# A change to a kernel

A Trainium2 kernel in raw Bass. Each change is traced through the code before it is run; then its result is given, and at the end why.

## The inputs

From the reference program:

~~~python
kernel_name = 'mk_flamingo_gated_d1_seqx_r2_f97a8c'
~~~

The reference program's inputs, by name, type and shape:

~~~text
x: float32 [2, 1024, 2048]
ctx_4096: float32 [2, 2048, 2048]
g_xattn: float32 [1]
g_ffn: float32 [1]
L0_xattn_x1_scale: float32 [1]
L0_xattn_x1_zp: float32 [1]
L0_xattn_x2_scale: float32 [1]
L0_xattn_x2_zp: float32 [1]
L0_ffn_kernel: bool [2048, 2048]
L0_ffn_scale: float32 []
~~~

## The kernel

This version passes the check below.

~~~python
from contextlib import ExitStack
import concourse.bass as bass
from concourse import mybir
def gated_quant_ffn_kernel(nc, x, ctx_in, g_attn, g_ffn, x1_scale, x1_zp, x2_scale, x2_zp, kw, kw_scale, out):
    F32, BF16, F16, F8, U8 = (mybir.dt.float32, mybir.dt.bfloat16, mybir.dt.float16,
                              mybir.dt.float8e4, mybir.dt.uint8)
    ALU, ACT = mybir.AluOpType, mybir.ActivationFunctionType
    AX = mybir.AxisListType
    B, S, D = x.shape
    K = ctx_in.shape[1]
    P = 128
    MT = S // P
    KT = K // P
    W = 512
    NC = D // W
    UK = W // P
    GK = 2
    NG = KT // GK
    EXC = round(D * 0.8)
    INH = -4.0
    EPS = 1e-5
    HS = 1024.0
    MAGIC = 1.5 * 2.0 ** 23
    QMAX = 255.0
    x_t = x.rearrange("b (m p) n -> b m p n", p=P)
    out_t = out.rearrange("b (m p) n -> b m p n", p=P)
    ctx_t = ctx_in.rearrange("b (t p) n -> b p t n", p=P)
    kw_t = kw.rearrange("(t p) n -> p t n", p=P)
    st = ExitStack()
    with st:
        def sb(name, shape, dt):
            return st.enter_context(nc.sbuf_tensor(name, shape, dt))
        def pb(name, shape, dt):
            return st.enter_context(nc.psum_tensor(name, shape, dt))
        def sem(name):
            return st.enter_context(nc.semaphore(name))
        X = sb("X", [P, MT, D], F32)
        A1T = sb("A1T", [P, KT, MT, P], BF16)
        A2 = sb("A2", [P, 2, KT, W], BF16)
        KW = sb("KW", [P, KT, D], F8)
        XT = sb("XT", [P, 2, NC, 2, UK, P], F16)
        stage = sb("stage", [P, 4, GK, W], F32)
        uf = sb("uf", [P, 2, W], F32)
        a1 = sb("a1", [P, 2, W], BF16)
        xn = sb("xn", [P, W], F32)
        hl = sb("hl", [P, 2, 2, W], F16)
        uw = XT[:, :, :, :, :, :].rearrange("p a c h t q -> p (a c h t q)").bitcast(F32)\
            .rearrange("p (a n) -> p a n", n=D)
        aw = [uf[:, :, :].rearrange("p a n -> p (a n)").bitcast(BF16),
              hl[:, :, :, :].rearrange("p a h n -> p (a h n)").bitcast(BF16)]
        acc = sb("acc", [P, GK, W], F16)
        sums = [acc[:, :, :],
                xn[:, :].bitcast(F16).rearrange("p (a n) -> p a n", a=GK)]
        ones = sb("ones", [P, P], F16)
        bn = sb("bn", [P, 2, NC, 6], F32)
        mv1 = sb("mv1", [P, 2, 2], F32)
        mv2 = sb("mv2", [P, 2, 2], F32)
        w1 = sb("w1", [P, 2, 4], F32)
        w2 = sb("w2", [P, 2, 4], F32)
        rs1 = sb("rs1", [P, 2, NC], F32)
        rsum = sb("rsum", [P, 1], F32)
        beta = sb("beta", [P, MT], F32)
        par = sb("par", [P, 32], F32)
        ksc = sb("ksc", [P, 1], F32)
        gate_t = sb("gate_t", [P, 1], F32)
        pcon = sb("pcon", [P, 4], F32)
        CONSTS = 6
        Y = [pb(f"Y{i}", [P, W], F32) for i in range(4)]
        corr = pb("corr", [P, NC, W], F32)
        kw_u8 = KW[:, :, :].bitcast(U8)
        KH = KT // 2
        far = KW[:, :, :].rearrange("p t n -> p (t n)").bitcast(F32)\
            .rearrange("p (s a n) -> p s a n", a=GK, n=W)
        NEAR, FAR = 4, 8
        def staged(g):
            return far[:, g - NEAR] if NEAR <= g < NEAR + FAR else stage[:, g % NEAR]
        (S1, S2, Z1, Z2, GA, GF, KS, R1, R2, C1, C2, D1, D2, N1, N2, TA, TF, AL, AD1, AD2, AK,
         AF) = range(22)
        def pc(i):
            return par[:, i:i + 1]
        scale_in = sem("scale_in")
        gain_in = sem("gain_in")
        x_first = [sem(f"x_first{m}") for m in range(MT)]
        x_next = [sem(f"x_next{i}") for i in range(2)]
        ctx_arrived = [sem(f"ctx_arrived{i}") for i in range(4)]
        far_arrived = [sem(f"far_arrived{i}") for i in range(FAR)]
        kw_in = [sem(f"kw_in{i}") for i in range(2)]
        out_stored = [sem(f"out_stored{i}") for i in range(2)]
        const_ready = sem("const_ready")
        const_step = sem("const_step")
        tanh_ready = sem("tanh_ready")
        par_step = sem("par_step")
        recip_ready = sem("recip_ready")
        center_ready = sem("center_ready")
        par_ready = sem("par_ready")
        kw_ready = sem("kw_ready")
        c_scaled = sem("c_scaled")
        c_rounded = sem("c_rounded")
        a2_ready = sem("a2_ready")
        first_sums = sem("first_sums")
        acc_ready = sem("acc_ready")
        acc_zeroed = sem("acc_zeroed")
        corr_raw = sem("corr_raw")
        corr_ready = sem("corr_ready")
        bn1_parts = sem("bn1_parts")
        var1_ready = sem("var1_ready")
        w1_ready = sem("w1_ready")
        u_scaled = sem("u_scaled")
        u_rounded = sem("u_rounded")
        a1_ready = sem("a1_ready")
        a1_turned = [sem(f"a1_turned{i}") for i in range(2)]
        rsum_ready = sem("rsum_ready")
        beta_ready = sem("beta_ready")
        bn2_parts = sem("bn2_parts")
        var2_ready = sem("var2_ready")
        w2_ready = sem("w2_ready")
        hi_ready = sem("hi_ready")
        xn_ready = sem("xn_ready")
        lo_ready = sem("lo_ready")
        xt_turned = [sem(f"xt_turned{i}") for i in range(2)]
        y_ready = sem("y_ready")
        pre_ready = sem("pre_ready")
        y_taken = sem("y_taken")
        pool_step = sem("pool_step")
        block = st.enter_context(nc.Block())
        half = MT // 2
        first_groups = [(0, 0), (0, 1), (1, 0), (0, 2), (1, 1), (1, 2), (0, 3), (1, 3), (0, 4), (0, 5), (0, 6),
                        (0, 7), (1, 4), (1, 5), (1, 6), (1, 7)]
        def g1(b, c, m):
            if b == 0 and c < 2:
                return first_groups.index((c, m))
            return b * 2 * MT * NC + c * MT + m
        def g2(b, m, q):
            return (2 * b + 1) * MT * NC + NC * m + q
        def a2_users_done(C):
            b, c = divmod(C, NC)
            return g1(b, c, MT - 1) + 1
        def units(L, q=0):
            return L if isinstance(L, int) and L < MT else L * NC + (q - MT * (NC - 1))
        def a1_turns(L, q=0):
            if isinstance(L, int) and L < MT:
                return 16 * (L // 2)
            return L * (8 * NC) + (16 * (q // 2) - 8 * NC * MT + 8 * MT)
        def xt_turns(b, T, q):
            return T * (8 * NC) + (8 * NC * MT * b + 16 * (q // 2))
        PRE_SPANS = [{2: (0, 3), 3: (3, 4)}, {1: (0, 2), 2: (2, 3), 3: (3, 4)}]
        PRES = [MT * len(spans) for spans in PRE_SPANS]
        LO, HI = 2, MT - 2
        def kw_factor(t):
            return 1.0 if (t + 1) * P <= EXC else INH if t * P >= EXC else ksc[:, :]
        def slots(eng, slot):
            for m in range(LO):
                slot(m, m)
            with eng.Fori(0, (HI - LO) // 2) as i:
                m = i * 2 + LO
                slot(m, LO)
                slot(m + 1, LO + 1)
            for m in range(HI, MT):
                slot(m, m)
        @block.sync
        def _(sp):
            def load_x(m):
                sp.dma_start(X[:, m, :], x_t[0, m]).then_inc(x_first[m], 16)
            def load_ctx(g, j=None):
                C, jj = divmod(g, NG)
                b, c = divmod(C, NC)
                if g >= NEAR + FAR:
                    sp.wait_ge(a2_ready, g - 3 if g >= 2 * NEAR + FAR else g - NEAR - FAR + 1)
                arrived = far_arrived[g - NEAR] if NEAR <= g < NEAR + FAR else ctx_arrived[g % NEAR]
                sp.dma_start(staged(g), ctx_t[b, :, jj * GK:(jj + 1) * GK, c * W:(c + 1) * W])\
                    .then_inc(arrived, 16)
            def load_kw(h):
                sp.wait_ge(a2_ready, NEAR + FAR)
                sp.dma_start(kw_u8[:, h * KH:(h + 1) * KH, :], kw_t[:, h * KH:(h + 1) * KH, :])\
                    .then_inc(kw_in[h], 16)
            def turn_tile(L):
                sp.wait_ge(a1_ready, units(L) + 1)
                sp.dma_start_transpose(A1T[:, :, L, :], aw[L % 2]).then_inc(a1_turned[L % 2], 16)
            def turn_a1(L, m, q):
                sp.wait_ge(a1_ready, units(L, q) + 1)
                sp.dma_start_transpose(A1T[:, q * UK:(q + 1) * UK, m, :], a1[:, q % 2])\
                    .then_inc(a1_turned[q % 2], 16)
            def turn_hl(b, T, q, p):
                if q == 0 and (not isinstance(T, int) or b or T >= 2):
                    sp.wait_ge(y_ready, T * NC + (g2(b, 0, 0) - NC) if not isinstance(T, int) or T >= 2
                               else g2(b - 1, MT - 2 + T, NC - 1) + 1)
                sp.wait_ge(lo_ready, T * NC + (b * MT * NC + q + 1))
                sp.dma_start_transpose(XT[:, p, q].rearrange("p h t c -> p (h t) c"),
                                       hl[:, q % 2].rearrange("p h n -> p (h n)"))\
                    .then_inc(xt_turned[q % 2], 16)
            load_x(0)
            sp.wait_ge(scale_in, 16 * 4)
            load_x(1)
            for i, t in ((GA, g_attn), (GF, g_ffn), (KS, kw_scale)):
                sp.dma_start(pc(i), t.rearrange("(a b) -> a b", a=1).broadcast_to([P, 1])).then_inc(gain_in, 16)
            for g in range(4, 8):
                load_ctx(g)
            turn_tile(0)
            load_ctx(8)
            load_ctx(9)
            load_x(2)
            load_ctx(10)
            load_ctx(11)
            turn_tile(1)
            load_ctx(12)
            load_ctx(13)
            load_x(3)
            load_ctx(14)
            load_ctx(15)
            load_x(4)
            turn_tile(2)
            load_x(5)
            turn_tile(3)
            load_x(6)
            turn_tile(4)
            load_x(7)
            for g in range(16, 20):
                load_ctx(g)
            turn_tile(5)
            load_kw(0)
            turn_tile(6)
            load_kw(1)
            turn_tile(7)
            for g in range(20, 4 * NG + 4):
                load_ctx(g)
            for q in range(NC):
                turn_hl(0, 0, q, 0)
            def store_out(b, m, par_):
                sp.wait_ge(y_taken, g2(b, m, NC - 1) + 1)
                sp.dma_start(out_t[b, m], X[:, m, :]).then_inc(out_stored[par_], 16)
            def stored(b, m, p):
                return 16 * (b * half) + 8 * (m - p + 2)
            def load_next(m, p):
                sp.wait_ge(out_stored[p], stored(0, m, p))
                sp.dma_start(X[:, m, :], x_t[1, m]).then_inc(x_next[p], 16)
            def turn_steps(b, m, s, q):
                if s < MT - 1:
                    if q == 0:
                        turn_hl(b, m + 1, 0, (s + 1) % 2)
                    if q < NC - 1:
                        turn_hl(b, m + 1, q + 1, (s + 1) % 2)
            def slot0(m, s):
                for q in range(NC):
                    turn_steps(0, m, s, q)
                    if s < LO:
                        load_ctx(4 * NG + NC * (s + 1) + q)
                    elif s < HI and q < 2:
                        load_ctx(5 * NG + NC + 2 * (s - LO) + q)
                    if s >= 1 and q == 0:
                        store_out(0, m - 1, (s - 1) % 2)
                    if s >= 1 and q == 1:
                        load_next(m - 1, (s - 1) % 2)
                    if s >= 2:
                        turn_a1(m + (MT - 2), m - 2, q)
            for m in range(MT):
                slot0(m, m)
            store_out(0, MT - 1, 1)
            turn_a1(2 * MT - 2, MT - 2, 0)
            turn_a1(2 * MT - 2, MT - 2, 1)
            load_next(MT - 1, 1)
            turn_a1(2 * MT - 2, MT - 2, 2)
            turn_a1(2 * MT - 2, MT - 2, 3)
            for q in range(NC):
                turn_a1(2 * MT - 1, MT - 1, q)
            for g in range(6 * NG + 4, 8 * NG):
                load_ctx(g)
            for q in range(NC):
                turn_hl(1, 0, q, 0)
            def slot1(m, s):
                for q in range(NC):
                    turn_steps(1, m, s, q)
                    if s >= 1 and q == 0:
                        p = (s - 1) % 2
                        sp.wait_ge(out_stored[p], stored(1, m - 3, p))
                        store_out(1, m - 1, p)
            for m in range(MT):
                slot1(m, m)
            sp.wait_ge(out_stored[1], stored(1, MT - 3, 1))
            for q, cols in ((NC - 2, slice(0, D - W)), (NC - 1, slice(D - W, D))):
                sp.wait_ge(y_taken, g2(1, MT - 1, q) + 1)
                sp.dma_start(out_t[1, MT - 1, :, cols], X[:, MT - 1, cols]).then_inc(out_stored[1], 16)
            sp.wait_ge(out_stored[0], 16 * MT)
            sp.wait_ge(out_stored[1], 16 * (MT + 1))
        @block.gpsimd
        def _(pool):
            nc.gpsimd.memset(ones[:, :], 1.0).then_inc(const_ready, 1)
            for i, v in enumerate((EPS, -0.5, HS, -HS)):
                nc.gpsimd.memset(pcon[:, i:i + 1], v).then_inc(const_ready, 1)
            nc.gpsimd.memset(ksc[:, :], 1.0).then_inc(const_step, 1)
            pool.wait_ge(const_step, 1)
            nc.gpsimd.affine_select(out=ksc[:, :], in_=ksc[:, :], compare_op=ALU.is_ge, fill=INH,
                                    base=EXC % P - 1, pattern=[[0, 1]], channel_multiplier=-1)\
                .then_inc(const_ready, 1)
            pool.wait_ge(const_ready, CONSTS)
            pool.wait_ge(recip_ready, 1)
            gt = nc.gpsimd.tensor_tensor
            def rstd1(L, p):
                pool.wait_ge(var1_ready, L + 1)
                if not isinstance(L, int) or L:
                    pool.wait_ge(w1_ready, L)
                w = w1[:, p]
                gt(w[:, 0:1], mv1[:, p, 1:2], pcon[:, 0:1], ALU.add).then_inc(pool_step, 1)
                yield
                gt(w[:, 1:2], w[:, 0:1], pcon[:, 1:2], ALU.pow).then_inc(pool_step, 1)
                yield
                if not isinstance(L, int) or L >= 2:
                    pool.wait_ge(u_scaled, units(L - 2, 3 if not isinstance(L, int) or L >= MT + 2 else 0) + 1)
                gt(w[:, 2:3], w[:, 1:2], pc(R1), ALU.mult).then_inc(pool_step, 1)
                yield
                gt(w[:, 0:1], w[:, 2:3], mv1[:, p, 0:1], ALU.mult).then_inc(pool_step, 1)
                yield
                gt(w[:, 3:4], pc(Z1), w[:, 0:1], ALU.subtract).then_inc(w1_ready, 1)
            def rstd2(T, p):
                pool.wait_ge(var2_ready, T + 1)
                if not isinstance(T, int) or T:
                    pool.wait_ge(w2_ready, T)
                w = w2[:, p]
                gt(w[:, 0:1], mv2[:, p, 1:2], pcon[:, 0:1], ALU.add).then_inc(pool_step, 1)
                yield
                gt(w[:, 1:2], w[:, 0:1], pcon[:, 1:2], ALU.pow).then_inc(pool_step, 1)
                yield
                if not isinstance(T, int) or T >= 2:
                    pool.wait_ge(hi_ready, T * NC - NC)
                    pool.wait_ge(lo_ready, T * NC - NC)
                gt(w[:, 2:3], w[:, 1:2], pcon[:, 2:3], ALU.mult).then_inc(pool_step, 1)
                yield
                gt(w[:, 0:1], w[:, 1:2], pcon[:, 3:4], ALU.mult).then_inc(pool_step, 1)
                yield
                gt(w[:, 3:4], w[:, 0:1], mv2[:, p, 0:1], ALU.mult).then_inc(w2_ready, 1)
            def run(base, gen, n0):
                k = n0
                for _ in gen:
                    k += 1
                    pool.wait_ge(pool_step, base + k)
            def summed(*js):
                for c, j in js:
                    if j == 1:
                        if c >= 2:
                            pool.wait_ge(corr_raw, c - 1)
                    else:
                        pool.wait_ge(first_sums, c * (NG - 1) + j - 1)
                    pool.wait_ge(a2_ready, c * NG + j + 1)
                    left = sums[c % 2] if j > 1 else A2[:, c % 2, 0:GK, :]
                    gt(sums[c % 2], left, A2[:, c % 2, j * GK:(j + 1) * GK, :], ALU.add).then_inc(first_sums, 1)
            todo = [(c, j) for c in range(NC) for j in range(1, NG)]
            run(0, rstd1(0, 0), 0)
            for L in range(1, MT):
                summed(*todo[2 * L - 2:2 * L])
                run(4 * L, rstd1(L, L % 2), 0)
            summed(*todo[2 * MT - 2:])
            for T in range(2):
                run(4 * (MT + T), rstd2(T, T), 0)
            at = 4 * (MT + 2)
            def slot0(m, s):
                base = m * 8 + (at if s == 0 else at - 4 - 4 * (s - HI if s > HI else 0))
                if s < HI:
                    run(base, rstd2(m + 2, s % 2), 0)
                if s >= 1:
                    run(base, rstd1(m + (MT - 1), (s - 1) % 2), 4 if s < HI else 0)
            slots(nc.gpsimd, slot0)
            at += 4 * (HI + MT - 1)
            run(at, rstd1(2 * MT - 1, 1), 0)
            at += 4
            for T in range(2):
                run(at + 4 * T, rstd2(MT + T, T), 0)
            at += 8
            with nc.gpsimd.Fori(0, HI // 2) as i:
                for p in range(2):
                    run(i * 8 + at, rstd2(i * 2 + (MT + 2 + p), p), 4 * p)
        @block.scalar
        def _(act):
            for i, t in ((S1, x1_scale), (S2, x2_scale), (Z1, x1_zp), (Z2, x2_zp)):
                act.dma_start(pc(i), t.rearrange("(a b) -> a b", a=1).broadcast_to([P, 1])).then_inc(scale_in, 16)
            for g in range(4):
                act.dma_start(stage[:, g], ctx_t[0, :, g * GK:(g + 1) * GK, 0:W]).then_inc(ctx_arrived[g], 16)
            act.wait_ge(scale_in, 16 * 4)
            act.wait_ge(recip_ready, 1)
            def ctx_scale(g, s):
                if isinstance(g, int) and NEAR <= g < NEAR + FAR:
                    act.wait_ge(far_arrived[g - NEAR], 16)
                    src = staged(g)
                else:
                    act.wait_ge(ctx_arrived[s], 16 if isinstance(g, int) and g < NEAR else (g - s) * 4 + (16 - 4 * FAR))
                    src = stage[:, s]
                nc.scalar.activation(src, src, ACT.Relu, bias=pc(Z2), scale=pc(R2)).then_inc(c_scaled, 1)
            def ctx_center(g, s, slot, j):
                act.wait_ge(c_rounded, g + 1)
                nc.scalar.activation(A2[:, slot, bass.ds(j * GK, GK), :], stage[:, s], ACT.Identity,
                                     bias=pc(N2)).then_inc(a2_ready, 1)
            def a2_free(C):
                if C >= 2:
                    act.wait_ge(y_ready, a2_users_done(C - 2))
                    if C - 2 < NC:
                        act.wait_ge(first_sums, (NG - 1) * (C - 1))
                    else:
                        act.wait_ge(acc_ready, NG * (C - 1 - NC))
            def scale(*gs):
                for g in gs:
                    ctx_scale(g, g % 4)
            def center(*gs):
                for g in gs:
                    C, j = divmod(g, NG)
                    if j == 0:
                        a2_free(C)
                    ctx_center(g, g % 4, C % 2, j)
            def quantized(C):
                g = C * NG
                center(*range(g, g + 4))
                scale(*range(g + 4, g + 8))
                center(*range(g + 4, g + 8))
            def tile_scale(L):
                act.wait_ge(w1_ready, L + 1)
                if L >= 2:
                    act.wait_ge(a1_ready, L - 1)
                nc.scalar.activation(uw[:, L % 2], X[:, L, :], ACT.Relu, bias=w1[:, L % 2, 3:4],
                                     scale=w1[:, L % 2, 2:3]).then_inc(u_scaled, 1)
            def tile_center(L):
                act.wait_ge(u_rounded, L + 1)
                if L >= 2:
                    act.wait_ge(a1_turned[L % 2], a1_turns(L))
                    act.wait_ge(beta_ready, L - 1)
                nc.scalar.activation(aw[L % 2], uw[:, L % 2], ACT.Identity, bias=pc(N1),
                                     accum_out=rs1[:, L % 2, 0:1]).then_inc(a1_ready, 1)
            def u_scale(L, q, p, m):
                if q == 0:
                    act.wait_ge(w1_ready, L + 1)
                act.wait_ge(a1_ready, units(L, q) - 1 if q >= 2 or not isinstance(L, int) or L > MT else MT)
                nc.scalar.activation(uf[:, q % 2], X[:, m, q * W:(q + 1) * W], ACT.Relu,
                                     bias=w1[:, p, 3:4], scale=w1[:, p, 2:3]).then_inc(u_scaled, 1)
            def u_center(L, q, p):
                act.wait_ge(u_rounded, units(L, q) + 1)
                act.wait_ge(a1_turned[q % 2], a1_turns(L, q))
                if q == 0:
                    act.wait_ge(beta_ready, L - 1)
                nc.scalar.activation(a1[:, q % 2], uf[:, q % 2], ACT.Identity, bias=pc(N1),
                                     accum_out=rs1[:, p, q:q + 1]).then_inc(a1_ready, 1)
            def ln1_tile(L):
                m, p = L % MT, L % 2
                u_scale(L, 0, p, m)
                for q in range(1, NC):
                    u_scale(L, q, p, m)
                    u_center(L, q - 1, p)
                u_center(L, NC - 1, p)
            def hi(b, T, q, p):
                if q == 0:
                    act.wait_ge(w2_ready, T + (b * MT + 1))
                if not isinstance(T, int) or b or T or q >= 2:
                    act.wait_ge(xt_turned[q % 2], xt_turns(b, T, q))
                nc.scalar.activation(hl[:, q % 2, 0], X[:, T, q * W:(q + 1) * W], ACT.Identity,
                                     bias=w2[:, p, 3:4], scale=w2[:, p, 2:3]).then_inc(hi_ready, 1)
            def convert_kw(*tiles):
                for t in tiles:
                    act.wait_ge(kw_in[t // KH], 16)
                    nc.scalar.activation(KW[:, t, :], kw_u8[:, t, :], ACT.Copy, scale=kw_factor(t),
                                         saturate=False).then_inc(kw_ready, 1)
            scale(0, 1, 2, 3)
            tile_scale(0)
            scale(4)
            act.wait_ge(gain_in, 16 * 3)
            nc.scalar.activation(par[:, TA:TF + 1], par[:, GA:GF + 1], ACT.Tanh).then_inc(tanh_ready, 1)
            act.wait_ge(center_ready, 1)
            tile_center(0)
            scale(5, 6, 7)
            tile_scale(1)
            scale(8, 9)
            tile_center(1)
            scale(10, 11)
            tile_scale(2)
            scale(12, 13)
            tile_center(2)
            scale(14, 15)
            for L in range(3, MT):
                tile_scale(L)
                tile_center(L)
            scale(16, 17, 18, 19)
            scale(*range(20, 28))
            convert_kw(0, 1)
            quantized(3)
            convert_kw(*range(2, KT - 4))
            for q in range(NC):
                hi(0, 0, q, 0)
                convert_kw(KT - 4 + q)
            hi(0, 1, 0, 1)
            def split_steps(b, m, s, q):
                if q < NC - 1:
                    if s < MT - 1:
                        hi(b, m + 1, q + 1, (s + 1) % 2)
                elif s < MT - 2:
                    hi(b, m + 2, 0, s % 2)
            def slot0(m, s):
                for q in range(NC):
                    split_steps(0, m, s, q)
                    if s >= 2:
                        u_scale(m + (MT - 2), q, s % 2, m - 2)
                    if s < LO:
                        scale(4 * NG + NC * s + q)
                        center(4 * NG + NC * s + q)
                        if s == LO - 1 and q == NC - 1:
                            a2_free(NC + 1)
                    elif s < HI and q in (1, 2):
                        j = (m - LO) * 2 + (q - 1)
                        sg = (5 * NG + 2 * (s - LO) + q - 1) % 4
                        ctx_scale(j + 5 * NG, sg)
                        ctx_center(j + 5 * NG, sg, 1, j)
                    if s >= 2:
                        u_center(m + (MT - 2), q, s % 2)
            slots(nc.scalar, slot0)
            scale(*range(6 * NG, 6 * NG + 4))
            ln1_tile(2 * MT - 2)
            ln1_tile(2 * MT - 1)
            quantized(6)
            scale(*range(7 * NG, 7 * NG + 4))
            quantized(7)
            for q in range(NC):
                hi(1, 0, q, 0)
            hi(1, 1, 0, 1)
            def slot1(m, s):
                for q in range(NC):
                    split_steps(1, m, s, q)
            slots(nc.scalar, slot1)
        @block.tensor
        def _(pe):
            pe.wait_ge(const_ready, CONSTS)
            def product1(b, c, m):
                C, y, L = b * NC + c, g1(b, c, m), b * MT + m
                if m:
                    pe.wait_ge(a2_ready, NG * (C + 1))
                if b == 0:
                    pe.wait_ge(a1_turned[m % 2], a1_turns(m) + 16)
                else:
                    for q in (NC - 2, NC - 1):
                        pe.wait_ge(a1_turned[q % 2], a1_turns(L, q) + 16)
                if y >= 4:
                    pe.wait_ge(y_taken, y - 3)
                for t in range(KT):
                    if m == 0 and t % GK == 0:
                        pe.wait_ge(a2_ready, NG * C + t // GK + 1)
                    last = nc.tensor.matmul(Y[y % 4][:, :], A1T[:, t, m, :], A2[:, C % 2, t, :],
                                            start=(t == 0), stop=(t == KT - 1))
                last.then_inc(y_ready, 1)
            def column_sums(C):
                if C >= NC:
                    pe.wait_ge(pre_ready, PRES[0])
                    pe.wait_ge(acc_ready, NG * (C + 1 - NC))
                else:
                    pe.wait_ge(first_sums, (NG - 1) * (C + 1))
                for t in range(GK):
                    src = acc[:, t, :] if C >= NC else sums[C % 2][:, t]
                    last = nc.tensor.matmul(corr[:, C % NC, :], ones[:, :], src,
                                            start=(t == 0), stop=(t == GK - 1))
                last.then_inc(corr_raw, 1)
            def product2(b, m, q, p):
                for t in range(KT):
                    if isinstance(m, int) and m == 0 and q == 0 and t % UK == 0:
                        u = t // UK
                        pe.wait_ge(xt_turned[u % 2], xt_turns(b, m, u) + 16)
                    for h in range(2):
                        last = nc.tensor.matmul(Y[q % 4][:, :], XT[:, p, t // UK, h, t % UK, :],
                                                KW[:, t, q * W:(q + 1) * W],
                                                start=(t == 0 and h == 0), stop=(t == KT - 1 and h == 1))
                last.then_inc(y_ready, 1)
            for c, m in first_groups:
                product1(0, c, m)
                if (c, m) in ((1, half - 1), (1, half)):
                    column_sums(0 if m < half else 1)
            for b in range(B):
                for c in range(2 if b == 0 else 0, NC):
                    for m in range(MT):
                        product1(b, c, m)
                        if m == 0 and b * NC + c > NC:
                            column_sums(b * NC + c)
                        if m == 0 and b == 0:
                            column_sums(c)
                def slot(m, s):
                    for q in range(NC):
                        pe.wait_ge(y_taken, m * NC + (g2(b, 0, q) - 3))
                        if q == 0 and s == 0:
                            if b == 0:
                                pe.wait_ge(kw_ready, KT)
                        elif q == 0:
                            for i in (NC - 2, NC - 1):
                                pe.wait_ge(xt_turned[i % 2], xt_turns(b, m, i) + 16)
                        if not isinstance(m, int):
                            nc.tensor.matmul(corr[:, NC - 1, 0:1], ones[:, :], ones[:, 0:1], start=True, stop=True)
                        product2(b, m, q, s % 2)
                    if b == 0 and s == LO - 1:
                        column_sums(NC)
                slots(nc.tensor, slot)
        @block.vector
        def _(dve):
            n = [0]
            def step(ins):
                n[0] += 1
                ins.then_inc(par_step, 1)
                dve.wait_ge(par_step, n[0])
            ts, tt = nc.vector.tensor_scalar, nc.vector.tensor_tensor
            dve.wait_ge(scale_in, 16 * 4)
            nc.vector.reciprocal(par[:, R1:R2 + 1], par[:, S1:S2 + 1]).then_inc(recip_ready, 1)
            def centers():
                z, c, d, ng = (par[:, i:i + 2] for i in (Z1, C1, D1, N1))
                step(ts(c, z, 0.0, QMAX, ALU.max, ALU.min))
                step(ts(c, c, MAGIC, None, ALU.add))
                step(ts(ng, c, -1.0, None, ALU.mult))
                step(ts(c, c, -MAGIC, None, ALU.add))
                tt(d, c, z, ALU.subtract).then_inc(center_ready, 1)
            def gains():
                dve.wait_ge(center_ready, 1)
                dve.wait_ge(gain_in, 16 * 3)
                dve.wait_ge(tanh_ready, 1)
                step(ts(pc(AL), pc(TA), pc(S1), pc(S2), ALU.mult, ALU.mult))
                step(ts(par[:, AD1:AD2 + 1], par[:, D1:D2 + 1], pc(AL), None, ALU.mult))
                ts(pc(AK), pc(AD1), pc(D2), float(K), ALU.mult, ALU.mult).then_inc(par_ready, 1)
                ts(pc(AF), pc(TF), pc(KS), 1.0 / HS, ALU.mult, ALU.mult).then_inc(par_ready, 1)
                dve.wait_ge(par_ready, 2)
            def gate(t):
                nc.vector.memset(t, 0.0)
            def stats(src, k, mv, parts, count, var_ready):
                if not isinstance(count, int) or count > 1:
                    dve.wait_ge(var_ready, count - 1)
                gate(mv)
                for q in range(NC):
                    last = nc.vector.bn_stats(bn[:, k, q], src[:, q * W:(q + 1) * W])
                last.then_inc(parts, 1)
                dve.wait_ge(parts, count)
                gate(gate_t[:, :])
                nc.vector.bn_aggr(mv, bn[:, k]).then_inc(var_ready, 1)
            def stats1(L, m, p, first=None):
                if first is not None:
                    dve.wait_ge(x_first[first], 16)
                else:
                    dve.wait_ge(x_next[p], (m - p) * 8 + 16)
                if not isinstance(L, int) or L >= 2:
                    dve.wait_ge(w1_ready, L - 1)
                stats(X[:, m], 0, mv1[:, p], bn1_parts, L + 1, var1_ready)
            def stats2(b, T, p):
                if isinstance(T, int):
                    dve.wait_ge(y_taken, g1(b, NC - 1, T) + 1)
                if not isinstance(T, int) or b or T >= 2:
                    dve.wait_ge(w2_ready, T + (b * MT - 1))
                    dve.wait_ge(lo_ready, T * NC + (b * MT - 1) * NC)
                stats(X[:, T], 1, mv2[:, p], bn2_parts, T + (b * MT + 1), var2_ready)
            def u_round(L, q):
                dve.wait_ge(u_scaled, units(L, q) + 1)
                ts(uf[:, q % 2], uf[:, q % 2], QMAX, MAGIC, ALU.min, ALU.add).then_inc(u_rounded, 1)
            def row_beta(L, m, p):
                if isinstance(L, int) and L < MT:
                    dve.wait_ge(a1_ready, L + 1)
                    src = rs1[:, p, 0:1]
                else:
                    dve.wait_ge(a1_ready, units(L, NC - 1) + 1)
                    dve.wait_ge(beta_ready, L)
                    nc.vector.reduce_sum(rsum[:, :], rs1[:, p], axis=AX.X).then_inc(rsum_ready, 1)
                    dve.wait_ge(rsum_ready, L - (MT - 1))
                    src = rsum[:, :]
                ts(beta[:, bass.ds(m, 1)], src, pc(AD2), pc(AK), ALU.mult, ALU.add).then_inc(beta_ready, 1)
            def tile_round(L):
                dve.wait_ge(u_scaled, L + 1)
                ts(uw[:, L % 2], uw[:, L % 2], QMAX, MAGIC, ALU.min, ALU.add).then_inc(u_rounded, 1)
            def ctx_round(g, s):
                dve.wait_ge(c_scaled, g + 1)
                src = staged(g) if isinstance(g, int) else stage[:, s]
                ts(src, src, QMAX, MAGIC, ALU.min, ALU.add).then_inc(c_rounded, 1)
            def rounded(*gs):
                for g in gs:
                    ctx_round(g, g % 4)
            def centered(*gs):
                for g in gs:
                    C, j = divmod(g, NG)
                    if j == 0 and C == 2:
                        dve.wait_ge(y_ready, a2_users_done(0))
                        dve.wait_ge(first_sums, NG - 1)
                    dve.wait_ge(c_rounded, g + 1)
                    ts(A2[:, C % 2, j * GK:(j + 1) * GK, :], staged(g), pc(N2), None, ALU.add)\
                        .then_inc(a2_ready, 1)
            def acc_zero(C):
                dve.wait_ge(corr_raw, C)
                nc.vector.memset(acc[:, :, :], 0.0).then_inc(acc_zeroed, 1)
                dve.wait_ge(acc_zeroed, C + 1 - NC)
            def ctx_sum(g, slot, j):
                dve.wait_ge(a2_ready, g + 1)
                if not isinstance(g, int) or g > NC * NG:
                    dve.wait_ge(acc_ready, g - NC * NG)
                tt(acc[:, :, :], acc[:, :, :], A2[:, slot, bass.ds(j * GK, GK), :], ALU.add)\
                    .then_inc(acc_ready, 1)
            def summed(*gs):
                for g in gs:
                    ctx_sum(g, g // NG % 2, g % NG)
            def ctx_granule(g):
                C, j = divmod(g, NG)
                if j == 0:
                    acc_zero(C)
                ctx_round(g, g % 4)
                if j:
                    summed(g - 1)
                if j == NG - 1:
                    summed(g)
            def scale_corr(C):
                dve.wait_ge(corr_raw, C + 1)
                cc = corr[:, C % NC, :]
                ts(cc, cc, pc(AD1), None, ALU.mult).then_inc(corr_ready, 1)
            def pre(b, c, m):
                first, end = PRE_SPANS[b][c]
                dve.wait_ge(corr_ready, b * NC + end)
                dve.wait_ge(beta_ready, b * MT + m + 1)
                if first < c:
                    dve.wait_ge(y_taken, g1(b, c - 1, m) + 1)
                xs = X[:, m, first * W:end * W]
                cs = corr[:, first:end, :].rearrange("p c n -> p (c n)")
                nc.vector.scalar_tensor_tensor(xs, xs, beta[:, m:m + 1], cs, ALU.add, ALU.add)\
                    .then_inc(pre_ready, 1)
            def take1(b, c, m):
                y = g1(b, c, m)
                if c in PRE_SPANS[b]:
                    dve.wait_ge(pre_ready, b * PRES[0] + MT * sorted(PRE_SPANS[b]).index(c) + m + 1)
                dve.wait_ge(y_ready, y + 1)
                xs = X[:, m, c * W:(c + 1) * W]
                nc.vector.scalar_tensor_tensor(xs, Y[y % 4][:, :], pc(AL), xs, ALU.mult, ALU.add)\
                    .then_inc(y_taken, 1)
            def take2(b, m, q):
                dve.wait_ge(y_ready, m * NC + (g2(b, 0, q) + 1))
                xs = X[:, m, q * W:(q + 1) * W]
                nc.vector.scalar_tensor_tensor(xs, Y[q % 4][:, :], pc(AF), xs, ALU.mult, ALU.add)\
                    .then_inc(y_taken, 1)
            def lo(b, T, q, p):
                tu = T * NC + (b * MT * NC + q)
                if q == 0:
                    dve.wait_ge(w2_ready, T + (b * MT + 1))
                if not isinstance(T, int) or b or T or q:
                    dve.wait_ge(lo_ready, tu)
                ts(xn[:, :], X[:, T, q * W:(q + 1) * W], mv2[:, p, 0:1], w2[:, p, 2:3],
                   ALU.subtract, ALU.mult).then_inc(xn_ready, 1)
                dve.wait_ge(xn_ready, tu + 1)
                dve.wait_ge(hi_ready, tu + 1)
                tt(hl[:, q % 2, 1], xn[:, :], hl[:, q % 2, 0], ALU.subtract).then_inc(lo_ready, 1)
            def groups(b, c, ms, beside=lambda m: None):
                ms = list(ms)
                if c in PRE_SPANS[b]:
                    pre(b, c, ms[0])
                for m, after in zip(ms, ms[1:] + [None]):
                    beside(m)
                    if after is not None and c in PRE_SPANS[b]:
                        pre(b, c, after)
                    take1(b, c, m)
            def beside_chunk(C, sums, ahead):
                g = C * NG
                rounds = {2: [g + 4], 3: [g + 5, g + 6], 4: [g + 7]}
                if ahead:
                    rounds.update({6: [g + 8, g + 9], 7: [g + 10, g + 11]})
                adds = {1: [g, g + 1], 2: [g + 2], 3: [g + 3], 4: [g + 4], 5: [g + 5], 6: [g + 6], 7: [g + 7]}
                def beside(m):
                    if sums and m == 0:
                        acc_zero(C)
                    rounded(*rounds.get(m, ()))
                    if sums:
                        summed(*adds.get(m, ()))
                return beside
            def stats_of(L):
                stats1(L, L, L % 2, first=L)
            stats_of(0)
            centers()
            def both(*gs):
                for g in gs:
                    rounded(g)
                    centered(g)
            both(0, 1, 2, 3)
            tile_round(0)
            stats_of(1)
            both(4, 5, 6, 7)
            tile_round(1)
            both(8, 9)
            gains()
            for L in range(2):
                row_beta(L, L, L)
            stats_of(2)
            both(10, 11)
            tile_round(2)
            both(12, 13)
            stats_of(3)
            row_beta(2, 2, 0)
            both(14, 15)
            taken = {3: 2, 4: 2, 5: 2, 6: 1, 7: 1}
            done = 0
            for L in range(3, MT):
                tile_round(L)
                if L + 1 < MT:
                    stats_of(L + 1)
                row_beta(L, L, L % 2)
                for c, m in first_groups[done:done + taken[L]]:
                    take1(0, c, m)
                done += taken[L]
            rounded(16, 17, 18, 19)
            for c, m in first_groups[done:first_groups.index((1, half))]:
                take1(0, c, m)
            plan = {half: ([], [16, 17, 18, 19]), half + 1: ([20, 21],) * 2, half + 2: ([22, 23],) * 2,
                    half + 3: ([24, 25, 26, 27], [])}
            def third_chunk(m):
                rounded(*plan[m][0])
                centered(*plan[m][1])
            groups(0, 1, range(half, MT), third_chunk)
            for c in range(3):
                scale_corr(c)
            groups(0, 2, range(MT), beside_chunk(3, sums=False, ahead=False))
            def last_chunk(b):
                scale_corr(b * NC + NC - 1)
                def split(m):
                    if 0 < m <= 2:
                        stats2(b, m - 1, m - 1)
                    if m >= MT - NC:
                        lo(b, 0, m - (MT - NC), 0)
                groups(b, NC - 1, range(MT), split)
                lo(b, 1, 0, 1)
            last_chunk(0)
            def split_steps(b, m, s, q):
                if s < MT - 2 and q == 2:
                    stats2(b, m + 2, s % 2)
                if q < NC - 1:
                    if s < MT - 1:
                        lo(b, m + 1, q + 1, (s + 1) % 2)
                elif s < MT - 2:
                    lo(b, m + 2, 0, s % 2)
                if q:
                    take2(b, m, q - 1)
                elif s:
                    take2(b, m - 1, NC - 1)
            def slot0(m, s):
                for q in range(NC):
                    split_steps(0, m, s, q)
                    if s < LO:
                        ctx_granule(4 * NG + NC * s + q)
                    elif s < HI and q in (1, 2):
                        j = (m - LO) * 2 + (q - 1)
                        sg = (5 * NG + 2 * (s - LO) + q - 1) % 4
                        ctx_round(j + 5 * NG, sg)
                        ctx_sum(j + 5 * NG, 1, j)
                    if s >= 2:
                        u_round(m + (MT - 2), q)
                    if q == NC - 1 and s >= 1:
                        stats1(m + (MT - 1), m - 1, (s - 1) % 2)
                if s == LO - 1:
                    acc_zero(NC + 1)
                if s >= 2:
                    row_beta(m + (MT - 2), m - 2, s % 2)
            slots(nc.vector, slot0)
            take2(0, MT - 1, NC - 1)
            for q in range(NC):
                u_round(2 * MT - 2, q)
            row_beta(2 * MT - 2, MT - 2, 0)
            groups(1, 0, range(2))
            stats1(2 * MT - 1, MT - 1, 1)
            groups(1, 0, [2])
            for q in range(NC):
                u_round(2 * MT - 1, q)
            row_beta(2 * MT - 1, MT - 1, 1)
            groups(1, 0, range(3, MT), lambda m: rounded(6 * NG + m - NC) if m >= NC else None)
            scale_corr(NC)
            scale_corr(NC + 1)
            groups(1, 1, range(MT), beside_chunk(6, sums=True, ahead=True))
            scale_corr(NC + 2)
            groups(1, 2, range(MT), beside_chunk(7, sums=True, ahead=False))
            last_chunk(1)
            def slot1(m, s):
                for q in range(NC):
                    split_steps(1, m, s, q)
            slots(nc.vector, slot1)
            take2(1, MT - 1, NC - 1)
_INS = ["x", "ctx_4096", "g_xattn", "g_ffn", "L0_xattn_x1_scale", "L0_xattn_x1_zp", "L0_xattn_x2_scale",
        "L0_xattn_x2_zp", "L0_ffn_kernel", "L0_ffn_scale"]
def kernel(**inputs):
    import numpy as np
    import concourse.bacc as bacc
    from concourse.bass_utils import run_bass_kernel_spmd
    nc = bacc.Bacc("TRN2", target_bir_lowering=False, num_devices=1)
    arrays, args = {}, []
    for name in _INS:
        a = np.ascontiguousarray(inputs[name])
        if a.ndim == 0:
            a = a.reshape(1)
        arrays[f"in_{name}"] = a
        args.append(nc.dram_tensor(f"in_{name}", a.shape, mybir.dt.from_np(a.dtype), kind="ExternalInput").ap())
    shape = arrays["in_x"].shape
    out = nc.dram_tensor("out", shape, mybir.dt.float32, kind="ExternalOutput").ap()
    gated_quant_ffn_kernel(nc, *args, out)
    r = run_bass_kernel_spmd(nc, [arrays], core_ids=[0])
    return r.results[0]["out"]
~~~

## The check

Each version is built for the chip and then run in the instruction-level simulator with its race detector on. The run must end, and the outputs must be finite and agree with the reference within bounds. A version can fail by a data race, a semaphore race, a deadlock, NaN or inf, wrong values, a read of memory that it has not written, or a refusal by the build. The simulator fills memory that was never written with NaN and refuses most reads of bytes that still belong to an earlier tile.

## Change 1, to the kernel above

~~~diff
--- before.py
+++ after.py
@@ -72,8 +72,11 @@
         far = KW[:, :, :].rearrange("p t n -> p (t n)").bitcast(F32)\
             .rearrange("p (s a n) -> p s a n", a=GK, n=W)
         NEAR, FAR = 4, 8
+        ROUND = NEAR + FAR
+        def in_far(g):
+            return isinstance(g, int) and g < 2 * ROUND and g % ROUND >= NEAR
         def staged(g):
-            return far[:, g - NEAR] if NEAR <= g < NEAR + FAR else stage[:, g % NEAR]
+            return far[:, g % ROUND - NEAR] if in_far(g) else stage[:, g % NEAR]
         (S1, S2, Z1, Z2, GA, GF, KS, R1, R2, C1, C2, D1, D2, N1, N2, TA, TF, AL, AD1, AD2, AK,
          AF) = range(22)
         def pc(i):
@@ -164,13 +167,13 @@
             def load_ctx(g, j=None):
                 C, jj = divmod(g, NG)
                 b, c = divmod(C, NC)
-                if g >= NEAR + FAR:
-                    sp.wait_ge(a2_ready, g - 3 if g >= 2 * NEAR + FAR else g - NEAR - FAR + 1)
-                arrived = far_arrived[g - NEAR] if NEAR <= g < NEAR + FAR else ctx_arrived[g % NEAR]
+                if g >= ROUND:
+                    sp.wait_ge(a2_ready, g - NEAR + 1 if g >= 2 * ROUND + NEAR else g - ROUND + 1)
+                arrived = far_arrived[g % ROUND - NEAR] if in_far(g) else ctx_arrived[g % NEAR]
                 sp.dma_start(staged(g), ctx_t[b, :, jj * GK:(jj + 1) * GK, c * W:(c + 1) * W])\
                     .then_inc(arrived, 16)
             def load_kw(h):
-                sp.wait_ge(a2_ready, NEAR + FAR)
+                sp.wait_ge(a2_ready, 2 * ROUND)
                 sp.dma_start(kw_u8[:, h * KH:(h + 1) * KH, :], kw_t[:, h * KH:(h + 1) * KH, :])\
                     .then_inc(kw_in[h], 16)
             def turn_tile(L):
@@ -207,21 +210,27 @@
             load_x(3)
             load_ctx(14)
             load_ctx(15)
+            turn_tile(2)
             load_x(4)
-            turn_tile(2)
             load_x(5)
             turn_tile(3)
             load_x(6)
+            load_x(7)
             turn_tile(4)
-            load_x(7)
             for g in range(16, 20):
                 load_ctx(g)
             turn_tile(5)
+            for g in range(20, 24):
+                load_ctx(g)
+            turn_tile(6)
+            for g in range(24, 28):
+                load_ctx(g)
+            turn_tile(7)
             load_kw(0)
-            turn_tile(6)
+            for g in range(28, 32):
+                load_ctx(g)
             load_kw(1)
-            turn_tile(7)
-            for g in range(20, 4 * NG + 4):
+            for g in range(32, 36):
                 load_ctx(g)
             for q in range(NC):
                 turn_hl(0, 0, q, 0)
@@ -344,10 +353,12 @@
                     gt(sums[c % 2], left, A2[:, c % 2, j * GK:(j + 1) * GK, :], ALU.add).then_inc(first_sums, 1)
             todo = [(c, j) for c in range(NC) for j in range(1, NG)]
             run(0, rstd1(0, 0), 0)
+            ahead, done = (0, 2, 4, 3, 2, 0, 1, 1), 0
             for L in range(1, MT):
-                summed(*todo[2 * L - 2:2 * L])
+                summed(*todo[done:done + ahead[L]])
+                done += ahead[L]
                 run(4 * L, rstd1(L, L % 2), 0)
-            summed(*todo[2 * MT - 2:])
+            summed(*todo[done:])
             for T in range(2):
                 run(4 * (MT + T), rstd2(T, T), 0)
             at = 4 * (MT + 2)
@@ -376,11 +387,12 @@
             act.wait_ge(scale_in, 16 * 4)
             act.wait_ge(recip_ready, 1)
             def ctx_scale(g, s):
-                if isinstance(g, int) and NEAR <= g < NEAR + FAR:
-                    act.wait_ge(far_arrived[g - NEAR], 16)
+                if in_far(g):
+                    act.wait_ge(far_arrived[g % ROUND - NEAR], 16 * (g // ROUND + 1))
                     src = staged(g)
                 else:
-                    act.wait_ge(ctx_arrived[s], 16 if isinstance(g, int) and g < NEAR else (g - s) * 4 + (16 - 4 * FAR))
+                    act.wait_ge(ctx_arrived[s], 16 * (g // ROUND + 1) if isinstance(g, int) and g < 2 * ROUND
+                                else (g - s) * 4 + (16 - 4 * 2 * FAR))
                     src = stage[:, s]
                 nc.scalar.activation(src, src, ACT.Relu, bias=pc(Z2), scale=pc(R2)).then_inc(c_scaled, 1)
             def ctx_center(g, s, slot, j):
@@ -469,14 +481,18 @@
             scale(12, 13)
             tile_center(2)
             scale(14, 15)
-            for L in range(3, MT):
-                tile_scale(L)
+            tile_scale(3)
+            tile_center(3)
+            tile_scale(4)
+            for L in range(4, MT):
+                if L + 1 < MT:
+                    tile_scale(L + 1)
                 tile_center(L)
-            scale(16, 17, 18, 19)
-            scale(*range(20, 28))
-            convert_kw(0, 1)
+                if L > 4:
+                    scale(2 * L + 6, 2 * L + 7)
+            scale(*range(22, 28))
             quantized(3)
-            convert_kw(*range(2, KT - 4))
+            convert_kw(*range(0, KT - 4))
             for q in range(NC):
                 hi(0, 0, q, 0)
                 convert_kw(KT - 4 + q)
@@ -778,24 +794,30 @@
             stats_of(3)
             row_beta(2, 2, 0)
             both(14, 15)
-            taken = {3: 2, 4: 2, 5: 2, 6: 1, 7: 1}
+            taken = {3: 2, 4: 2, 5: 2, 6: 2, 7: 1}
             done = 0
             for L in range(3, MT):
                 tile_round(L)
-                if L + 1 < MT:
-                    stats_of(L + 1)
+                if L == 3:
+                    stats_of(4)
+                if L + 2 < MT:
+                    stats_of(L + 2)
                 row_beta(L, L, L % 2)
                 for c, m in first_groups[done:done + taken[L]]:
                     take1(0, c, m)
                 done += taken[L]
-            rounded(16, 17, 18, 19)
-            for c, m in first_groups[done:first_groups.index((1, half))]:
+                if L > 5:
+                    rounded(2 * L + 4, 2 * L + 5)
+            left = first_groups[done:first_groups.index((1, half))]
+            for i, (c, m) in enumerate(left):
                 take1(0, c, m)
-            plan = {half: ([], [16, 17, 18, 19]), half + 1: ([20, 21],) * 2, half + 2: ([22, 23],) * 2,
-                    half + 3: ([24, 25, 26, 27], [])}
+                if i < 2:
+                    rounded(20 + 2 * i, 21 + 2 * i)
+            plan = {half: ([24, 25], [16, 17, 18, 19]), half + 1: ([26, 27], [20, 21, 22, 23])}
             def third_chunk(m):
-                rounded(*plan[m][0])
-                centered(*plan[m][1])
+                if m in plan:
+                    centered(*plan[m][1])
+                    rounded(*plan[m][0])
             groups(0, 1, range(half, MT), third_chunk)
             for c in range(3):
                 scale_corr(c)
~~~

### Trace

1. The diff in order.
- `in_far`/`staged`: the far slots (views of KW) get a second round.
- `load_ctx`: new `a2_ready` thresholds and `far_arrived` index. `load_kw`: `a2_ready` 12 becomes 24.
- Sync order: x loads, turns, ctx loads 20 to 35 and kw loads are rearranged.
- Pool: `ahead` redistributes the `first_sums` adds.
- `ctx_scale`: new arrival counts.
- ScalarE: `tile_scale` runs one tile ahead, scales 16 to 21 move into the loop, `convert_kw(0, 1)` moves later.
- VectorE: stats run one tile ahead, `taken[6]` becomes 2, and `rounded`/`centered` for 16 to 27 are moved (`c_rounded`, `a2_ready`, A2 slot 0).

2. Shapes. `first_groups` names m 0 to 7, so MT=8. c goes to 3, so NC=4. The granule numbers give NG=8 and KT=16. KW is 16*2048 = 32768 bytes per partition, and a far slot is 2*512*4 = 4096 bytes, so 8 slots fit exactly. ROUND=12, and `in_far` holds for g 4..11 and 16..23. Stage takes 0..3, 12..15, 24..27, then g%4.

3. Are slots reused too early? g=12: stage 0 after g=0, wait 1. g=16: far 0 after g=4, wait 5. g=23: far 7 after g=11, wait 12. g=24: stage 0 after g=12, wait 13. g=28: after g=24, wait `g - NEAR + 1` = 25. g=35: after 31, wait 32. Each threshold equals previous user + 1. It is right provided `a2_ready` counts granules in order.

4. Arrival counts. g=16: `far_arrived[0]` at 16*(16//12+1) = 32, its second load. g=12: `ctx_arrived[0]` at 32. g=24: 24*4+16-64 = 48, the third load. g=28: 64, the fourth. A register g makes `in_far` false and takes the formula; g=40 gives 112, the seventh load of slot 0 (0, 12, 24, 28, 32, 36, 40). Counts close.

5. Does the new sync order cycle? `load_x(4)` follows `turn_tile(2)`, which needs `tile_center(2)` and `tile_round(2)`; VectorE issues that round before `stats_of(4)`. `load_x(6)` and `load_x(7)` follow `turn_tile(3)`, and `stats_of(6)` sits after `tile_round(4)` while `tile_round(3)` came earlier. Loads 16..19 follow `turn_tile(4)`, and ScalarE first scales 16 after `tile_center(5)`. Loads 24..27 need `a2_ready` 13..16, given by `both(12, 13)` and `both(14, 15)`. `load_kw(0)` needs 24, after all turns are issued. No cycle.

6. ScalarE one ahead. `tile_scale(5)` overwrites `uw[:, 1]` before `tile_center(4)`; it waits `a1_ready` 4, so `tile_center(3)` has read that half. It needs `w1_ready` 6, from `stats_of(5)` in the L=3 trip. `stats_of(6)` rewrites `mv1[:, 0]` and waits `w1_ready` 5, so tile 4 is consumed. The last trip L=7 scales 20, 21. Buffers close.

7. Pool. `ahead` gives 2, 4, 3, 2, 0, 1, 1 for L=1..7, total 13. Before `rstd1(2)`, adds (0,3)..(0,6) need `a2_ready` up to 7, and `both(4..7)` precedes `stats_of(2)`. Before `rstd1(3)`, (1,2) needs 11, and `both(10, 11)` precedes `stats_of(3)`. Before `rstd1(4)`, (1,4) needs 13, also earlier. The remainder starts at (1,7). No stall.

8. VectorE takes: 2+2+2+2+1 = 9, so `left` is indices 9, 10, 11; rounds 20,21 and 22,23 go beside the first two. All of 16..23 are rounded once. The plan centres 16..19 at m=4 and 20..23 at m=5, and rounds 24,25 at m=4 and 26,27 at m=5. Every granule is handled once.

9. Who increments `a2_ready`? VectorE `centered` does for g up to 23, and ScalarE `ctx_center` from 24. Is the hand-over ordered? `center(24)` waits `c_rounded` 25, then `a2_free(3)`: `y_ready` at `g1(0,1,7)+1` = 16, and `first_sums` at 14. In the old plan `rounded(24..27)` stood at m=7, after `centered([22, 23])` on the same in-order queue, so `c_rounded` 25 implied the DVE had passed granule 23.

10. In the new plan at m=4 the order is centered 16..19, rounded 24, 25, `take1(0,1,4)`, and only at m=5 centered 20..23. So `c_rounded` 25 and 26 arrive with `a2_ready` at 20. Does `y_ready` 16 order it? Product y=15 waits `y_taken` 12, met by group index 11 before m=4, and `a2_ready` 16. `column_sums(1)` after y=12 waits `first_sums` 14, which needs `a2_ready` 16. None depends on centred 20..23. ScalarE's earlier `scale(22..27)` needs loads whose waits reach only 16.

11. So ScalarE's increments for 24 and 25 and VectorE's for 20..23 are unordered on one semaphore. Count 21 may mean granule 20 or granule 24. `product1(0,2,0)` waits 21 at t=8 and reads `A2[:, 0, 8]`, which granule 20 writes; its wait for `y_taken` 13 precedes `centered(20)`. Count 24 in `load_kw(1)` can be reached with 22, 23 uncentred, while KW's second half covers far slots 4..7. Pool adds for c=2 have the same exposure.

12. Would timing hide it? After `take1(0,1,4)` VectorE has only four short centres, while TensorE still has three 16-matmul products before y=16. Hence data are likely correct in the simulated schedule, so wrong values or a deadlock are unlikely, yet no wait fixes the order.

13. Forecast: slots, arrival counts and queue orders close. The hand-over of `a2_ready` from VectorE to ScalarE does not, because `rounded(24, 25)` now precedes `centered(20..23)`. The first fault expected is a wait on `a2_ready` that different increments can meet; the data races on A2 and KW are its consequences.

Verdict before the run: it fails with a semaphore race (chance of passing: 14 in 100).

### Result

The version failed with a semaphore race.

~~~text
SemaphoreRace: Activation (I-1094) increments semaphore 138:a2_ready from 24 to 25 and is not ordered after SP (I-121)'s wait for it >= 24, which can be met by DVE (I-5138) (incremented it to 21), DVE (I-5140) (incremented it to 22), DVE (I-5142) (incremented it to 23), DVE (I-5144) (incremented it to 24) and also by DVE (I-5138) (incremented it to 21), DVE (I-5140) (incremented it to 22), DVE (I-5142) (incremented it to 23) and this update: on hardware the wait may pass after either.
~~~

## Trying a fix

Steps 10 and 11 found it: the DVE increments to 21 through 24 are `centered` of granules 20 to 23, and Activation's 24 to 25 is `ctx_center(24)`. SP's wait is `load_kw`. `rounded(24)` must follow `centered(23)`; moving it in `plan` needs no new semaphore.

~~~diff
--- before.py
+++ after.py
@@ -814,5 +814,5 @@
                 if i < 2:
                     rounded(20 + 2 * i, 21 + 2 * i)
-            plan = {half: ([24, 25], [16, 17, 18, 19]), half + 1: ([26, 27], [20, 21, 22, 23])}
+            plan = {half: ([], [16, 17, 18, 19]), half + 1: ([24, 25, 26, 27], [20, 21, 22, 23])}
             def third_chunk(m):
                 if m in plan:
~~~

With `third_chunk` centring before it rounds, `c_rounded` 25 now follows VectorE's increment of `a2_ready` to 24, so ScalarE's increment to 25 follows every increment those waits count. All four rounds need only `scale(24..27)`, whose loads wait for at most 16, so no cycle appears. Round and centre totals stay the same. The remaining risk is a separate fault in the new stats, Pool or KW order that this message hid. Chance of passing: 85 in 100.

The patched version passed the check.

The run confirms that this one-line move in `plan` clears the reported race and that nothing behind it fails the check; the patched version was not run on a chip. It cures the fault: `c_rounded` 25 again implies all 24 VectorE centres. It gives up rounding 24 and 25 at m=4, ahead of those centres, and keeps the rest. From granule 24 on ScalarE alone raises `a2_ready`, so no other hand-over needs mending.

## Why change 1 failed

The rule is that an increment that a wait did not count must be ordered after that wait or after the increments it counted. Before the change `rounded` of 24..27 stood at m=7, behind `centered([22, 23])` on VectorE's FIFO queue.

`load_kw(0)` itself is harmless: it overwrites far slots 0..3, centred by count 20. But `product1(0, 2, 0)` could read A2 before granule 20 is written. The Trainium skill's overview calls engines unsynchronized, so a chip can be harmed; that schedule was not run.

The trace in hindsight. The forecast was right; steps 9 and 10 decided it. Step 9 has one order wrong, without effect on the argument: `center` calls `a2_free(3)` before `ctx_center` waits for `c_rounded` 25. Step 11 is false in "Count 24 in `load_kw(1)` can be reached with 22, 23 uncentred", if taken as an exposure of KW: before `load_kw(1)` the SP queue passes `load_ctx(31)`, which waits for 28. ScalarE cannot centre 26 until `c_rounded` 27, behind `centered` of 20..23, so 28 needs all 24 VectorE increments and four from ScalarE. Step 13's "data races on A2 and KW" is therefore false for KW; only A2 is exposed. The first result settles that the hand-over is unordered, and the patched version passes once it is ordered. Step 12's timing remains a guess.

To carry over. When a reorder moves the step that releases a second engine, check whether the first engine has made all its increments of their shared semaphore by then. If it has not, each wait that could count the second engine's increments in place of the first's needs those increments ordered after it or after the ones it is meant to count. To see which data are exposed, recount each wait with the increments interleaved, including earlier waits on the waiting queue.
